# A change to a kernel

A Trainium2 kernel in raw Bass. Each change is traced through the code before it is run; then its result is given, and at the end why.

## The inputs

From the reference program:

~~~python
kernel_name = 'mk_decoder_postln_d4_seqx_r8_b44de6'
~~~

The reference program's inputs, by name, type and shape:

~~~text
x: float32 [4, 512, 128]
ctx_1024: float32 [4, 77, 128]
mask_1x1xSxS2_ik0: int32 [1, 1, 512, 77]
L0_attn_Wq: float32 [128, 128]
L0_attn_bq: float32 [128]
L0_attn_Wk: float32 [128, 128]
L0_attn_bk: float32 [128]
L0_attn_Wv: float32 [128, 128]
L0_attn_bv: float32 [128]
L0_attn_Wo: float32 [128, 128]
L0_attn_bo: float32 [128]
L0_xattn_Wk1: float32 [16, 128, 8]
L0_xattn_Wv1: float32 [16, 128, 8]
L0_xattn_Wq1: float32 [16, 128, 8]
L0_xattn_Wo1: float32 [128, 128]
L0_xattn_bo1: float32 [128]
L0_xattn_Wk2: float32 [16, 128, 8]
L0_xattn_Wv2: float32 [16, 128, 8]
L0_xattn_Wq2: float32 [16, 128, 8]
L0_xattn_Wo2: float32 [128, 128]
L0_xattn_bo2: float32 [128]
L0_xattn_Wf: float32 [128, 128]
L0_xattn_bf: float32 [128]
L0_xattn_g1: float32 [128]
L0_xattn_b1: float32 [128]
L0_xattn_g2: float32 [128]
L0_xattn_b2: float32 [128]
L0_xattn_g3: float32 [128]
L0_xattn_b3: float32 [128]
L0_ffn_w_int8: int32 [128, 128]
L0_ffn_weight_scale: float32 []
L0_ffn_bias: float32 [128]
L1_attn_Wq: float32 [128, 128]
L1_attn_bq: float32 [128]
L1_attn_Wk: float32 [128, 128]
L1_attn_bk: float32 [128]
L1_attn_Wv: float32 [128, 128]
L1_attn_bv: float32 [128]
L1_attn_Wo: float32 [128, 128]
L1_attn_bo: float32 [128]
L1_xattn_Wq: float32 [128, 128]
L1_xattn_bq: float32 [128]
L1_xattn_Wk: float32 [128, 128]
L1_xattn_bk: float32 [128]
L1_xattn_Wv: float32 [128, 128]
L1_xattn_bv: float32 [128]
L1_xattn_Wo: float32 [128, 128]
L1_xattn_bo: float32 [128]
L1_ffn_Wr: float32 [128, 8]
L1_ffn_br: float32 [8]
L1_ffn_W1: float32 [8, 128, 512]
L1_ffn_b1: float32 [8, 512]
L1_ffn_W2: float32 [8, 512, 128]
L1_ffn_b2: float32 [8, 128]
L2_attn_encoder_hidden_states: float32 [1, 256, 128]
L2_attn_scorer_logits: float32 [1, 256]
L2_attn_ln1_g: float32 [128]
L2_attn_ln1_b: float32 [128]
L2_attn_c_attn_w: float32 [128, 384]
L2_attn_c_attn_b: float32 [384]
L2_attn_attn_proj_w: float32 [128, 128]
L2_attn_attn_proj_b: float32 [128]
L2_attn_lnx_g: float32 [128]
L2_attn_lnx_b: float32 [128]
L2_attn_q_attn_w: float32 [128, 128]
L2_attn_q_attn_b: float32 [128]
L2_attn_x_kv_w: float32 [128, 256]
L2_attn_x_kv_b: float32 [256]
L2_attn_x_proj_w: float32 [128, 128]
L2_attn_x_proj_b: float32 [128]
L2_attn_ln2_g: float32 [128]
L2_attn_ln2_b: float32 [128]
L2_attn_fc_w: float32 [128, 512]
L2_attn_fc_b: float32 [512]
L2_attn_mlp_proj_w: float32 [512, 128]
L2_attn_mlp_proj_b: float32 [128]
L2_xattn_Wq: float32 [128, 128]
L2_xattn_bq: float32 [128]
L2_xattn_Wk: float32 [128, 128]
L2_xattn_bk: float32 [128]
L2_xattn_Wv: float32 [128, 128]
L2_xattn_bv: float32 [128]
L2_xattn_Wo: float32 [128, 128]
L2_xattn_bo: float32 [128]
L2_ffn_Wr: float32 [128, 16]
L2_ffn_br: float32 [16]
L2_ffn_W1: float32 [16, 128, 512]
L2_ffn_b1: float32 [16, 512]
L2_ffn_W2: float32 [16, 512, 128]
L2_ffn_b2: float32 [16, 128]
L3_attn_in_proj_weight: float32 [3072, 128]
L3_attn_in_proj_bias: float32 [3072]
L3_attn_out_proj_weight: float32 [128, 1024]
L3_attn_out_proj_bias: float32 [128]
L3_xattn_Wq: float32 [128, 128]
L3_xattn_bq: float32 [128]
L3_xattn_Wk: float32 [128, 128]
L3_xattn_bk: float32 [128]
L3_xattn_Wv: float32 [128, 128]
L3_xattn_bv: float32 [128]
L3_xattn_Wo: float32 [128, 128]
L3_xattn_bo: float32 [128]
L3_ffn_ws1: float32 [128, 128]
L3_ffn_bs1: float32 [128]
L3_ffn_ws2: float32 [128, 128]
L3_ffn_bs2: float32 [128]
L3_ffn_We1: float32 [31, 128, 128]
L3_ffn_Be1: float32 [31, 128]
L3_ffn_We2: float32 [31, 128, 128]
L3_ffn_Be2: float32 [31, 128]
L3_ffn_Wr: float32 [128, 31]
L3_ffn_br: float32 [31]
~~~

## The kernel

This version passes the check below. Parts that the changes do not touch are left out, as marked.

~~~python
from contextlib import ExitStack
import numpy as np
import concourse.bass as bass
from concourse import mybir
F32 = mybir.dt.float32
BF16 = mybir.dt.bfloat16
I32 = mybir.dt.int32
ALU = mybir.AluOpType
ACT = mybir.ActivationFunctionType
AX_X = mybir.AxisListType.X
P = 128
B, S, D = 4, 512, 128
QT = S // P
U = 2
H, DH = 16, D // 16
SC = 77
SE = 256
NB = 6
R_BIAS = NB * DH
R_MAX = R_BIAS + 3
R_END = R_MAX + 2
HG = 4
MASKED = -(2.0 ** 100)
# ... lines 24 to 26 left out
LH, LD = 16, 64
LP = LH * LD
G3 = P // B
U3 = 4
BAND = [(kt, qt) for qt in range(QT) for kt in range(max(qt - 1, 0), min(qt + 2, QT))]
PACKED = (
# ... lines 33 to 44 left out
ROWS = (
# ... lines 46 to 50 left out
def offsets(names):
    at, out = 0, {}
    for name, width in names:
        out[name] = (at, width)
        at += width
    return out, at
PACK_AT, PACK_W = offsets(PACKED)
ROW_AT, ROW_W = offsets(ROWS)
def since(eng, sem, n):
    if n > 0:
        eng.wait_ge(sem, n)
class Own:
    def __init__(self, eng, sem):
        self.eng, self.sem, self.n = eng, sem, 0
    def mark(self, ins):
        ins.then_inc(self.sem, 1)
        self.n += 1
    def wait(self):
        since(self.eng, self.sem, self.n)
class Stage:
    def __init__(self, nc, *names):
        self.nc, self.names = nc, names
    def __enter__(self):
        self.ctx = ExitStack()
        self.sems = [self.ctx.enter_context(self.nc.semaphore(n)) for n in self.names]
        self.block_ctx = ExitStack()
        self.block = self.block_ctx.enter_context(self.nc.Block())
        return self.block, *self.sems
    def __exit__(self, *e):
        self.block_ctx.__exit__(*e)
        if e[0] is None:
            numbers = sorted(s.num for s in self.sems)
            starts = [n for n in numbers if n - 1 not in numbers]
            ends = [n for n in numbers if n + 1 not in numbers]
            for first, last in zip(starts, ends):
                self.nc.gpsimd.sem_clear(range(first, last + 1))
            self.nc.all_engine_barrier()
        self.ctx.__exit__(*e)
        return False
class Attention:
    def __init__(self, name, q, kv, nk, scale, post, masks=None, rope=False, bias=None, local=False,
# ... lines 92 to 95 left out
        self.kn = min(nk, P)
        self.kt = (nk + P - 1) // P
        causal = masks == "causal"
        self.keys_of = [(t + 1) * P if causal else nk for t in range(QT)]
        self.first_q = [k * P if causal else 0 for k in range(self.kt)]
        self.mb = 1 if self.kt == 1 else 2
        self.max_steps, self.exp_steps = [], []
        for t in range(QT):
            per = min(512 // self.keys_of[t], HG)
            banks = [[(t, j) for j in range(j0, j0 + per)] for j0 in range(0, HG, per)]
            self.max_steps += [banks[b:b + self.mb] for b in range(0, len(banks), self.mb)]
        for k in range(self.kt):
            per = 512 // (S - self.first_q[k])
            self.exp_steps += [(k, range(j0, j0 + per)) for j0 in range(0, HG, per)]
def build(nc, io):
    ctx = ExitStack()
    with ctx:
        def sb(name, shape, dt=F32):
            return ctx.enter_context(nc.sbuf_tensor(name, shape, dt))
        def ps(name, shape):
            return ctx.enter_context(nc.psum_tensor(name, shape, F32))
        pack = sb("pack", [P, PACK_W])
        rows = sb("rows", [1, ROW_W])
        def col(name, a=0, b=None):
            at, width = PACK_AT[name]
            return pack[:, at + a:at + (width if b is None else b)]
        def row(name):
            at, width = ROW_AT[name]
            return rows[0:1, at:at + width]
# ... lines 125 to 146 left out
        k_parts = sb("k_parts", [P, 3, S], BF16)
        values = sb("values", [P, U, QT, H, 32])
        o_raw = sb("o_raw", [P, S])
        probs = sb("probs", [P, 2, HG, S])
        maxima = sb("maxima", [P, 4, QT, HG])
        max_parts = sb("max_parts", [P, 2, QT, 2, HG], BF16)
# ... lines 153 to 173 left out
        psE = ps("psE", [P, 2, 512])
        psA = ps("psA", [P, 512])
        psB = ps("psB", [P, 512])
        psO = psM[:, 2:4, :]
        loads = ctx.enter_context(nc.semaphore("loads"))
        loads3 = ctx.enter_context(nc.semaphore("loads3"))
        with Stage(nc, "cast", "zeroed", "halves_cast", "rolled", "own") as (block, cast, zeroed, halves_cast, rolled, own):
            mask_q_i = probs[:, 0, 0, 0:QT * SC].bitcast(I32)
            mask_k_i = probs[0:SC, 0, 1, :].bitcast(I32)
            w_q8_i = probs[:, 0, 2, 0:D].bitcast(I32)
            @block.sync
            def _(sp):
# ... lines 186 to 204 left out
            def _(pool):
                nc.gpsimd.memset(zeros_bf[:], 0.0).then_inc(cast, 1)
                nc.gpsimd.memset(k_stack[:], 1.0).then_inc(cast, 1)
                nc.gpsimd.memset(q_stack[:], 1.0).then_inc(cast, 1)
                nc.gpsimd.memset(values[:], 1.0)
                nc.gpsimd.memset(gates[:], 1.0)
                nc.gpsimd.memset(ones[:], 1.0)
# ... lines 212 to 234 left out
        def inverse_root(me, y, v):
            n = v.shape[1]
            me.mark(nc.vector.tensor_scalar(y.bitcast(I32), v.bitcast(I32), -0.5, 1597463007.0, ALU.mult, ALU.add))
            me.wait()
            for _ in range(4):
                t = newton[:, 0:n]
                me.mark(nc.vector.scalar_tensor_tensor(out=t, in0=y, scalar=-0.5, in1=y, op0=ALU.mult, op1=ALU.mult))
                me.wait()
                me.mark(nc.vector.tensor_tensor(t, t, v, ALU.mult))
                me.wait()
                me.mark(nc.vector.scalar_tensor_tensor(out=y, in0=t, scalar=1.5, in1=y, op0=ALU.add, op1=ALU.mult))
                me.wait()
# ... lines 247 to 262 left out
        def turn(pe, out, src, n=QT):
            for t in range(n):
                last = nc.tensor.transpose(out[:, t * P:(t + 1) * P], src[:, t, :], ident)
            return last
        def tokens_out(pe, out, lhsT, rhs, bias):
            for t in range(QT):
                last = nc.tensor.matmul(out[:, t * P:t * P + rhs.shape[-1]], lhsT[:, t * P:(t + 1) * P], rhs,
                                        start=True, stop=bias is None)
                if bias is not None:
                    last = nc.tensor.matmul(out[:, t * P:t * P + rhs.shape[-1]], ones[0:1, :], bias,
                                            start=False, stop=True)
            return last
        def max_mask(c, t):
            if c.masks == "causal":
                return masks_bf, 0, t * P, P
            if c.masks == "tril2" and t < 2:
                return masks_bf, 2 * P, t * P, (2 - t) * P
            if c.masks == "given":
                return ctx_mask_q, t * SC, 0, SC
            return None
        def exp_mask(c, k):
            if c.masks == "causal":
                return masks_bf, P, 0, P
            if c.masks == "tril2":
                return masks_bf, (5 - k) * P, 0, (k + 1) * P
            if c.masks == "given":
                return ctx_mask_k, 0, 0, S
            return None
        def plan(c):
            at = []
            def put(time, *item):
                at.append((time, len(at), item))
            groups = U * HG
            slot = {True: 3.6, False: 10.6 if c.masks is None else 7.5}[c.kt == 1]
            n_max = [(step, b) for step, banks in enumerate(c.max_steps) for b in range(len(banks))]
            for s in range(groups + 2):
                if s < groups:
                    for i, (step, b) in enumerate(n_max):
                        put(slot * (s + (i + 0.5) / len(n_max)), "max", s, step, b)
                    put(slot * (s + 1.02), "split", s)
                    put(slot * (s + 1.25), "rows", s)
                    put(slot * (s + 3.6), "gather", s)
                if s >= 2:
                    for i in range(len(c.exp_steps)):
                        put(slot * (s + (i + 0.6) / len(c.exp_steps)), "exp", s - 2, i)
            for n in range(U):
                t0 = -1000.0 if n == 0 else max(0.1, slot * HG * n - 36.0)
                gap = 1.9
                for i, what in enumerate(("q", "k", "v", "rq", "rk") if c.rope else ("q", "k", "v")):
                    put(t0 + gap * i, what, n)
                put(t0 + gap, "bias_rows", n)
                if n == 0:
                    put(t0 + 20.0, "k_first")
                pace = min(0.9, (slot * HG * n - t0 - 3 * gap - 0.5) / (4 * NB))
                for i in range(2 * NB):
                    put(t0 + 3 * gap + pace * i, "q_move", n, i)
                    if n:
                        put(t0 + 3 * gap + pace * (i + 2 * NB), "k_move", n, i)
                done = slot * (HG * n + 6.6)
                put(done + 0.3, "local", n)
                put(done + 1.5, "turn", n)
                put(done + 3.5, "out", n)
                put(done + 14.5, "back", n)
            at.sort()
            order, waiting, last_exp = [], [], []
            for _, _, item in at:
                order.append(item)
                if item[0] != "exp":
                    continue
                g, i = item[1:]
                waiting = [(left - 1, g1, k1) for left, g1, k1 in waiting]
                k = c.exp_steps[i][0]
                if i + 1 == len(c.exp_steps) or c.exp_steps[i + 1][0] != k:
                    waiting.append((2, g, k))
                over = (g, i) == (groups - 1, len(c.exp_steps) - 1)
                while waiting and (over or waiting[0][0] == 0):
                    _, g1, k1 = waiting.pop(0)
                    order.append(("values", g1, k1))
                    if k1 == c.kt - 1:
                        order.append(("o_copy", g1))
            return order
        def attention(c):
            nk, kn, KT, name = c.nk, c.kn, c.kt, c.name
            NM, NE = len(c.max_steps), len(c.exp_steps)
            order = plan(c)
            banks_x = [psB] + ([psM[:, 2, :], psM[:, 3, :]] if c.mb == 1 else [])
            NX = len(banks_x)
            x_use = {}
            for item in order:
                if item[0] in ("q", "k", "v", "rq", "rk", "rows", "gather", "turn", "out", "back") or (
                        item[0] == "local" and c.local):
                    x_use[item[0:2]] = len(x_use)
            QD, KD = 2 * NB, 2 * NB
            k_extra = (2 * 3 if c.bias is not None else 2 if c.zero_bias_rows else 0)
            kd_of = 16 * (KD + k_extra)
            exps_of = [sum(1 for k1, _ in c.exp_steps if k1 <= k) for k in range(KT)]
            with Stage(nc, "max_scored", "max_taken", "exp_scored", "exp_taken", "pv_done", "x_full0", "x_full1",
                       "x_full2", "x_free0", "x_free1", "x_free2", "q_split", "k_split", "k_roped", "q_moved0",
                       "q_moved1", "k_moved0", "k_moved1", "max_split", "rows_moved0", "rows_moved1", "o_copied",
                       "out_ready", "own_dve", "own_pool") as (
                           block, max_scored, max_taken, exp_scored, exp_taken, pv_done, x_full0, x_full1,
                           x_full2, x_free0, x_free1, x_free2, q_split, k_split, k_roped, q_moved0,
                           q_moved1, k_moved0, k_moved1, max_split, rows_moved0, rows_moved1, o_copied,
                           out_ready, own_dve, own_pool):
                q_moved, k_moved = [q_moved0, q_moved1], [k_moved0, k_moved1]
                rows_moved = [rows_moved0, rows_moved1]
                x_full, x_free = [x_full0, x_full1, x_full2], [x_free0, x_free1, x_free2]
                def wait_full(eng, what, i):
                    n = x_use[what, i]
                    eng.wait_ge(x_full[n % NX], n // NX + 1)
                    return banks_x[n % NX], x_free[n % NX]
                def wait_freed(eng, what, i):
                    n = x_use[what, i]
                    eng.wait_ge(x_free[n % NX], n // NX + 1)
                def pair_of(g, j):
                    return HG * (g % 2) + j
                @block.tensor
                def _(pe):
                    def bank_x(what, i):
                        n = x_use[what, i]
                        since(pe, x_free[n % NX], n // NX)
                        return banks_x[n % NX], x_full[n % NX]
                    def add_mask(view, lo, mask, opens):
                        both, at, _, wide = mask
                        for half in range(2):
                            side = 0 if 64 * half == lo else 1
                            last = nc.tensor.matmul(view, ident_bf[lo:lo + 64, side, 0:view.shape[0]],
                                                    both[lo:lo + 64, side, at:at + wide].unsqueeze(1)
                                                    .to_broadcast([64, view.shape[1], wide]),
                                                    start=opens and half == 0, stop=not opens and half == 1)
                        return last
                    def masked_heads(out, n_heads, width, lo, mask, score):
                        view = out[:, 0:n_heads * width].rearrange("p (h k) -> p h k", h=n_heads)
                        whole = mask is not None and mask[3] == width
                        if whole:
                            add_mask(view, lo, mask, True)
                        for i in range(n_heads):
                            last = score(i, out[:, i * width:(i + 1) * width], not whole, mask is None or (whole and i == n_heads - 1))
                            if mask is not None and not whole:
                                last = add_mask(view[:, i:i + 1, mask[2]:mask[2] + mask[3]], lo, mask, False)
                        return last
                    for item in order:
                        task = item[0]
                        if task == "max":
                            s, step, b = item[1:]
                            u, g = divmod(s, HG)
                            lo = 64 * (g // 2)
                            if g == 0 and step == 0 and b == 0:
                                pe.wait_ge(q_moved[u], 16 * QD)
                                pe.wait_ge(k_moved[u], kd_of)
                            n = NM * s + step
                            if b == 0:
                                since(pe, max_taken, n - 1)
                            out = psM[:, c.mb * (n % 2) + b, :]
                            heads = c.max_steps[step][b]
                            t = heads[0][0]
                            keys, mask = c.keys_of[t], max_mask(c, t)
                            last = masked_heads(
                                out, len(heads), keys, lo, mask, lambda i, to, start, stop: nc.tensor.matmul(
                                    to, q_stack[lo:lo + R_MAX, u, pair_of(g, heads[i][1]), t * P:(t + 1) * P],
                                    k_stack[lo:lo + R_MAX, u, pair_of(g, heads[i][1]), 0:keys], start=start, stop=stop))
                            if b == len(c.max_steps[step]) - 1:
                                last.then_inc(max_scored, 1)
                        elif task == "exp":
                            s, i = item[1:]
                            u, g = divmod(s, HG)
                            lo = 64 * (g // 2)
                            if i == 0:
                                pe.wait_ge(rows_moved[s % 2], 32 * (s // 2 + 1))
                            n = NE * s + i
                            since(pe, exp_taken, n - 1)
                            k, heads = c.exp_steps[i]
                            q0 = c.first_q[k]
                            width, mask = S - q0, exp_mask(c, k)
                            out = psE[0:kn, n % 2, :]
                            last = masked_heads(
                                out, len(heads), width, lo, mask, lambda i, to, start, stop: nc.tensor.matmul(
                                    to, k_stack[lo:lo + R_END, u, pair_of(g, heads[i]), k * P:k * P + kn],
                                    q_stack[lo:lo + R_END, u, pair_of(g, heads[i]), q0:S], start=start, stop=stop))
                            last.then_inc(exp_scored, 1)
                        elif task == "values":
                            s, k = item[1:]
                            u, g = divmod(s, HG)
                            pe.wait_ge(exp_taken, NE * s + exps_of[k])
                            if k == 0:
                                since(pe, o_copied, s)
                                if g == 0:
                                    wait_freed(pe, "v", u)
                            q0 = c.first_q[k]
                            for j in range(HG):
                                h = 2 * pair_of(g, j) + g // 2
                                last = nc.tensor.matmul(psA[32 * j:32 * j + 32, q0:S], values[0:kn, u, k, h, :],
                                                        probs[0:kn, (KT * s + k) % 2, j, q0:S], start=k == 0,
                                                        stop=k == KT - 1, tile_position=(0, 32 * j))
                            last.then_inc(pv_done, 1)
                        elif task == "q":
                            i = item[1]
                            out, full = bank_x("q", i)
                            nc.tensor.matmul(out[:, :], col(f"{name}_wq"), c.q(i), start=True, stop=True).then_inc(full, 1)
                        elif task == "k":
                            i = item[1]
                            out, full = bank_x("k", i)
                            nc.tensor.matmul(out[:, 0:nk], col(f"{name}_wk"), c.kv(i), start=True, stop=True)\
                                .then_inc(full, 1)
                        elif task == "v":
                            i = item[1]
                            out, full = bank_x("v", i)
                            for k in range(KT):
                                has = f"{name}_bv" in ROW_AT
                                last = nc.tensor.matmul(out[0:kn, k * D:(k + 1) * D], c.kv(i)[:, k * P:k * P + kn],
                                                        col(f"{name}_wv"), start=True, stop=not has)
                                if has:
                                    last = nc.tensor.matmul(out[0:kn, k * D:(k + 1) * D], ones[0:1, 0:kn],
                                                            row(f"{name}_bv"), start=False, stop=True)
                            last.then_inc(full, 1)
                        elif task == "rq":
                            i = item[1]
                            wait_freed(pe, "q", i)
                            out, full = bank_x("rq", i)
                            nc.tensor.matmul(out[:, :], col("rot"), q_full, start=True, stop=True).then_inc(full, 1)
                        elif task == "rk":
                            i = item[1]
                            wait_freed(pe, "k", i)
                            out, full = bank_x("rk", i)
                            nc.tensor.matmul(out[:, :], col("rot"), k_full, start=True, stop=True).then_inc(full, 1)
                        elif task == "rows":
                            s = item[1]
                            pe.wait_ge(max_split, s + 1)
                            out, full = bank_x("rows", s)
                            out = out[0:2 * HG, :].bitcast(BF16)
                            for t in range(QT):
                                last = nc.tensor.transpose(out[:, t * P:(t + 1) * P],
                                                           max_parts[:, s % 2, t].rearrange("p a j -> p (a j)"),
                                                           ident_bf[:, 0, :])
                            last.then_inc(full, 1)
                        elif task == "gather":
                            s = item[1]
                            pe.wait_ge(o_copied, s + 1)
                            out, full = bank_x("gather", s)
                            turn(pe, out, o_raw[:].rearrange("p (t n) -> p t n", n=P)).then_inc(full, 1)
                        elif task == "local" and c.local:
                            i = item[1]
                            out, full = bank_x("local", i)
                            for t in range(QT):
                                kts = [k for k, q in BAND if q == t]
                                for k in kts:
                                    at = BAND.index((k, t)) * P
                                    last = nc.tensor.matmul(out[:, t * P:(t + 1) * P], col("band", at, at + P),
                                                            values[:, i, k, :, 0:DH], start=(k == kts[0]),
                                                            stop=(k == kts[-1]))
                            last.then_inc(full, 1)
                        elif task == "turn":
                            i = item[1]
                            if c.local:
                                wait_freed(pe, "local", i)
                            else:
                                wait_freed(pe, "gather", HG * i + HG - 1)
                            out, full = bank_x("turn", i)
# ... lines 521 to 531 left out
                def move_k(eng, n, i):
                    j, hb = divmod(i, 2)
                    lo = 64 * hb + DH * j
                    part = (0, 1, 2, 0, 1, 0)[j]
                    if i == 0:
                        eng.wait_ge(k_split, n + 1)
                    eng.dma_start(k_stack[lo:lo + DH, n, :, 0:nk], k_parts[64 * hb:64 * hb + 64, part, 0:nk])\
                        .then_inc(k_moved[n], 16)
                @block.scalar
                def _(act):
                    for item in order:
                        task = item[0]
                        if task == "k":
                            i = item[1]
                            src, free = wait_full(act, "k", i)
                            since(act, k_split, i)
                            bk = col(f"{name}_bk") if f"{name}_bk" in PACK_AT else 0.0
                            nc.scalar.activation(k_full[:, 0:nk], src[:, 0:nk], ACT.Identity, bias=bk).then_inc(free, 1)
                        elif task == "v":
                            i = item[1]
                            src, free = wait_full(act, "v", i)
                            nc.scalar.copy(values[0:kn, i, 0:KT, :, 0:DH],
                                           src[0:kn, 0:KT * D].rearrange("p (k h d) -> p k h d", k=KT, h=H))\
                                .then_inc(free, 1)
                        elif task == "k_first":
                            for i in range(KD):
                                move_k(act, 0, i)
                        elif task == "exp":
                            s, i = item[1:]
                            k, heads = c.exp_steps[i]
                            n, m = NE * s + i, KT * s + k
                            since(act, pv_done, m - 1)
                            act.wait_ge(exp_scored, n + 1)
                            q0 = c.first_q[k]
                            nc.scalar.activation(probs[0:kn, m % 2, heads[0]:heads[-1] + 1, q0:S],
                                                 psE[0:kn, n % 2, 0:len(heads) * (S - q0)].rearrange(
                                                     "p (h q) -> p h q", h=len(heads)), ACT.Exp).then_inc(exp_taken, 1)
                        elif task == "rows":
# ... lines 570 to 573 left out
                        elif task == "o_copy":
                            s = item[1]
                            act.wait_ge(pv_done, KT * (s + 1))
                            if s:
                                wait_full(act, "gather", s - 1)
                            nc.scalar.copy(o_raw[:], psA[:]).then_inc(o_copied, 1)
                        elif task == "turn":
                            i = item[1]
# ... lines 582 to 585 left out
                        elif task == "back":
                            i = item[1]
                            src, free = wait_full(act, "back", i)
                            if c.post.affine:
                                g, b = (col(v) for v in c.post.affine)
                                nc.scalar.activation(c.post.dest[:, i, :], src[:, :], ACT.Identity, bias=b, scale=g)\
                                    .then_inc(free, 1)
                            else:
                                nc.scalar.copy(c.post.dest[:, i, :], src[:, :]).then_inc(free, 1)
                def split_q(dve, me):
                    me.mark(nc.vector.tensor_copy(q_parts[:, 0, :], q_full))
                    me.wait()
                    me.mark(nc.vector.tensor_tensor(q_tmp, q_full, q_parts[:, 0, :], ALU.subtract))
                    me.wait()
                    me.mark(nc.vector.tensor_copy(q_parts[:, 1, :], q_tmp))
                    me.wait()
                    nc.vector.tensor_tensor(q_parts[:, 2, :], q_tmp, q_parts[:, 1, :], ALU.subtract).then_inc(q_split, 1)
                @block.vector
                def _(dve):
                    me = Own(dve, own_dve)
                    for item in order:
                        task = item[0]
                        if task == "q":
                            i = item[1]
                            src, free = wait_full(dve, "q", i)
                            bq = col(f"{name}_bq") if f"{name}_bq" in PACK_AT else 0.0
                            nc.vector.tensor_scalar(q_full, src[:, :], bq, c.scale, ALU.add, ALU.mult).then_inc(free, 1)
                            if c.rope:
# ... lines 614 to 662 left out
                        elif task == "gather":
                            s = item[1]
                            u, g = divmod(s, HG)
                            src, free = wait_full(dve, "gather", s)
                            if u and g == 0:
                                wait_freed(dve, "turn", u - 1)
                            sums = src[:, :].rearrange("p (t h e) -> p t h e", t=QT, h=HG)
# ... lines 670 to 676 left out
                            nc.vector.tensor_tensor(dest, sums[:, :, :, 0:DH],
                                                    share.unsqueeze(3).to_broadcast([P, QT, HG, DH]), ALU.mult)\
                                .then_inc(free, 1)
                        elif task == "local" and c.local:
                            i = item[1]
                            src, free = wait_full(dve, "local", i)
# ... lines 683 to 747 left out
        def flat(ap):
            return ap.rearrange("p t d -> p (t d)")
        class Post:
            def __init__(self, run, turned, dest, affine=None):
                self.run, self.turned, self.dest, self.affine = run, turned, dest, affine
        def add_norm(dve, me, u, y, free):
            me.mark(nc.vector.tensor_tensor(flat(yt[:, u]), flat(y), flat(xt[:, u]), ALU.add))
            me.wait()
            dve.sem_inc(free, 1)
            layer_norm(me, xt[:, u], yt[:, u], 1e-5)
        def relu_add_norm(dve, me, u, y, free):
            me.mark(nc.vector.scalar_tensor_tensor(out=flat(yt[:, u]), in0=flat(y), scalar=0.0, in1=flat(xt[:, u]),
                                                   op0=ALU.max, op1=ALU.add))
            me.wait()
            dve.sem_inc(free, 1)
            layer_norm(me, yt[:, u], yt[:, u], 1e-6)
        def gain_shift(me, out, g, b):
            for t in range(QT):
                me.mark(nc.vector.tensor_tensor(out[:, t, :], out[:, t, :], col(g), ALU.mult))
            me.wait()
            for t in range(QT):
                me.mark(nc.vector.tensor_tensor(out[:, t, :], out[:, t, :], col(b), ALU.add))
            me.wait()
        def twice_norm(dve, me, u, y, free):
            me.mark(nc.vector.tensor_scalar(flat(yt[:, u]), flat(y), 0.0, 2.0, ALU.max, ALU.mult))
            me.wait()
            dve.sem_inc(free, 1)
            layer_norm(me, yt[:, u], yt[:, u], 1e-6)
            gain_shift(me, yt[:, u], "g2", "b2")
        def inner_first(dve, me, u, y, free):
            me.mark(nc.vector.tensor_tensor(flat(hres[:, u]), flat(y), flat(xt[:, u]), ALU.add))
            me.wait()
            dve.sem_inc(free, 1)
            layer_norm(me, yt[:, u], hres[:, u], 1e-5)
        def inner_second(dve, me, u, y, free):
            me.mark(nc.vector.tensor_tensor(flat(hres[:, u]), flat(y), flat(hres[:, u]), ALU.add))
            me.wait()
            dve.sem_inc(free, 1)
            layer_norm(me, yt[:, u], hres[:, u], 1e-5)
        def turn_stage(src, dest, before=None, affine=None):
            with Stage(nc, "ready", "full", "free", "own") as (block, ready, full, free, own):
                @block.vector
                def _(dve):
                    me = Own(dve, own)
                    for u in range(U):
                        if before is not None:
                            before(me, u)
                        dve.sem_inc(ready, 1)
                @block.tensor
                def _(pe):
                    for u in range(U):
                        pe.wait_ge(ready, u + 1)
                        since(pe, free, u)
                        turn(pe, psA, src[:, u]).then_inc(full, 1)
                @block.scalar
                def _(act):
                    for u in range(U):
                        act.wait_ge(full, u + 1)
                        if affine:
                            g, b = (col(v) for v in affine)
                            nc.scalar.activation(dest[:, u, :], psA[:], ACT.Identity, bias=b, scale=g).then_inc(free, 1)
                        else:
                            nc.scalar.copy(dest[:, u, :], psA[:]).then_inc(free, 1)
        def linear_stage(inT, w, bias, after, before=None):
            with Stage(nc, "ready", "a_full", "a_free", "b_full", "b_free", "done", "own") as (
# ... lines 813 to 815 left out
                def _(dve):
                    me = Own(dve, own)
                    if before is not None:
                        for u in range(U):
                            before(me, u)
                            dve.sem_inc(ready, 1)
                    for u in range(U):
                        dve.wait_ge(b_full, u + 1)
                        after(dve, me, u, psB[:].rearrange("p (t d) -> p t d", d=D), b_free)
                        dve.sem_inc(done, 1)
                @block.tensor
                def _(pe):
                    if before is not None:
                        for u in range(U):
                            pe.wait_ge(ready, u + 1)
                            since(pe, a_free, u)
                            turn(pe, psA, yt[:, u]).then_inc(a_full, 1)
                    for u in range(U):
                        if before is not None:
# ... lines 835 to 837 left out
                    for u in range(U):
                        pe.wait_ge(done, u + 1)
                        since(pe, a_free, (turns - 1) * U + u)
                        turn(pe, psA, xt[:, u]).then_inc(a_full, 1)
                @block.scalar
                def _(act):
                    for n in range(turns * U):
                        act.wait_ge(a_full, n + 1)
                        dest = xT if n >= (turns - 1) * U else inT
                        nc.scalar.copy(dest[:, n % U, :], psA[:]).then_inc(a_free, 1)
        def l0x_tail(dve, me, u, y, free):
            me.mark(nc.vector.scalar_tensor_tensor(out=flat(yt[:, u]), in0=flat(y), scalar=0.0, in1=flat(yt[:, u]),
                                                   op0=ALU.max, op1=ALU.add))
            me.wait()
            dve.sem_inc(free, 1)
            layer_norm(me, yt[:, u], yt[:, u], 1e-6)
            gain_shift(me, yt[:, u], "g3", "b3")
            me.mark(nc.vector.tensor_tensor(flat(yt[:, u]), flat(yt[:, u]), flat(xt[:, u]), ALU.add))
            me.wait()
            layer_norm(me, xt[:, u], yt[:, u], 1e-5)
# ... lines 858 to 897 left out
        def mlp_stage():
            with Stage(nc, "h_full", "h_done", "y_full", "y_free", "x_done", "a_full", "own") as (
                    block, h_full, h_done, y_full, y_free, x_done, a_full, own):
                @block.tensor
                def _(pe):
# ... lines 903 to 917 left out
                    for u in range(U):
                        pe.wait_ge(x_done, 2 * u + 1)
                        turn(pe, psA, xt[:, u]).then_inc(a_full, 1)
                        pe.wait_ge(x_done, 2 * u + 2)
                @block.scalar
                def _(act):
                    for n in range(U * FT1):
                        u, f = divmod(n, FT1)
                        act.wait_ge(h_full, n + 1)
                        nc.scalar.activation(probs[:, u % 2, f, :], psE[:, n % 2, :], ACT.Gelu_apprx_tanh,
                                             bias=col("fc_b", f, f + 1)).then_inc(h_done, 1)
                    for u in range(U):
                        act.wait_ge(a_full, u + 1)
                        nc.scalar.copy(xT[:, u, :], psA[:]).then_inc(x_done, 1)
                @block.vector
                def _(dve):
# ... lines 934 to 949 left out
            def per_token(ap):
                return ap.unsqueeze(2).to_broadcast(wide)
# ... lines 952 to 986 left out
        def moe_stage(li, n_exp, n_routed, top, ft, func, weights, per_slot, store=None,
                      residuals=1):
            b1 = f"e{li}_b1"
            J = U * n_exp
            RING = 4
            only_act = func != ACT.Relu
            def hidden_bank(n):
                if only_act:
                    return psM[:, n % 2, :]
                return (psM if n % 2 == 0 else psE)[:, n // 2 % 2, :]
            with Stage(nc, "w_loaded0", "w_loaded1", "w_loaded2", "w_loaded3", "r_full", "r_max", "r_exp", "g_ready", "b_full", "b_free", "a_full", "a_free",
# ... lines 998 to 1001 left out
                def hidden_taken(eng, n):
                    if only_act:
                        since(eng, act_h, n)
                    else:
                        since(eng, act_h, (n + 1) // 2)
                        since(eng, dve_h, n // 2)
                @block.sync
                def _(sp):
                    for n in range(J // per_slot):
                        since(sp, down, per_slot * (n - RING + 1))
                        sp.dma_start(experts[:, n % RING, :], io[weights][n % (n_exp // per_slot)])\
                            .then_inc(w_loaded[n % RING], 16)
                    if store is not None:
                        for u in range(U):
                            sp.wait_ge(x_done, u + 1)
                            sp.dma_start(store(u), xt[:, u:u + 1]).then_inc(stored, 16)
                        sp.wait_ge(stored, 16 * U)
                def w_of(j, up, f):
                    at = (j % per_slot) * 2 * ft * P + (0 if up else ft * P) + f * P
                    return experts[:, j // per_slot % RING, at:at + P]
                @block.tensor
                def _(pe):
# ... lines 1024 to 1037 left out
                    def down_proj(j):
                        hidden_taken(pe, ft * (j + 1))
                        since(pe, taken, j - 1)
                        for t in range(QT):
                            for f in range(ft):
                                last = nc.tensor.matmul(psO[:, j % 2, t * P:(t + 1) * P],
                                                        probs[:, j % 2, f, t * P:(t + 1) * P], w_of(j, False, f),
                                                        start=f == 0, stop=f == ft - 1)
                        last.then_inc(down, 1)
# ... lines 1047 to 1068 left out
                    if store is None:
                        for u in range(U):
                            pe.wait_ge(x_done, u + 1)
                            since(pe, a_free, U + u)
                            turn(pe, psA, xt[:, u]).then_inc(a_full, 1)
                def hidden(eng, j, f):
                    u, n = j // n_exp, ft * j + f
                    e = j % n_exp
                    eng.wait_ge(h_full, n + 1)
                    if f < 2:
                        since(eng, down, j - 1)
                    return probs[:, j % 2, f, :], hidden_bank(n), col(b1, e * ft + f, e * ft + f + 1)
                @block.scalar
                def _(act):
                    for u in range(U):
# ... lines 1084 to 1086 left out
                        for e in range(n_exp):
# ... lines 1088 to 1092 left out
                            if e == 0:
                                act.wait_ge(a_full, u + 1)
                                nc.scalar.copy(gatesT[0:n_exp, u, :], psA[0:n_exp, :]).then_inc(a_free, 1)
                    if store is None:
                        for u in range(U):
                            act.wait_ge(a_full, U + u + 1)
                            nc.scalar.copy(xT[:, u, :], psA[:]).then_inc(a_free, 1)
                def gated(dve, me, j):
                    u, e = divmod(j, n_exp)
                    dve.wait_ge(down, j + 1)
                    me.wait()
                    for t in range(QT):
                        last = nc.vector.scalar_tensor_tensor(out=hres[:, u, t, :], in0=psO[:, j % 2, t * P:(t + 1) * P],
                                                              scalar=gates[:, u, t, e:e + 1], in1=hres[:, u, t, :],
                                                              op0=ALU.mult, op1=ALU.add)
                        me.mark(last)
                    me.wait()
                    dve.sem_inc(taken, 1)
# ... lines 1111 to 1113 left out
                    def hidden_of(j):
                        for f in range(ft):
                            if not only_act and (ft * j + f) % 2 == 1:
                                out, src, bias = hidden(dve, j, f)
                                nc.vector.tensor_scalar(out, src, bias, 0.0, ALU.add, ALU.max).then_inc(dve_h, 1)
# ... lines 1119 to 1142 left out
        def group_attention(first):
            HB = 4
            NG = LH // HB
# ... lines 1146 to 1158 left out
            with Stage(nc, "x_in", "x_out", "b_full", "b_free", "a_full", "a_free", "s_full", "s_free", "p_ready",
# ... lines 1160 to 1163 left out
                def _(sp):
                    for w in range(U3):
                        sp.dma_start(xg[:, w, :].rearrange("p (b n) -> p b n", b=B),
                                     x_all[:, :, bass.ds(first + w * G3, G3)]).then_inc(x_in, 16)
                    for w in range(U3):
                        sp.wait_ge(a_free, 4 * (w + 1))
                        sp.dma_start(x_all[:, :, bass.ds(first + w * G3, G3)],
                                     xg[:, w, :].rearrange("p (b n) -> p b n", b=B)).then_inc(x_out, 16)
                    sp.wait_ge(x_out, 16 * U3)
                @block.tensor
                def _(pe):
                    for w in range(U3):
                        pe.wait_ge(x_in, 16 * U3)
                        x_w = xg[:, w, :]
                        since(pe, a_free, 4 * w)
                        nc.tensor.transpose(psA[:, 0:P], x_w, ident).then_inc(a_full, 1)
                        for n in range(4):
                            since(pe, b_free, 7 * w + n)
# ... lines 1182 to 1192 left out
                        def scores(g):
                            m = NG * w + g
                            pe.wait_ge(b_free, 7 * w + 4)
                            since(pe, s_free, m - 1)
                            out = psM[:, m % 2, :]
                            nc.tensor.matmul(out, ident_bf[:, 0, :], same_bf[:], start=True, stop=False)
                            for j, h in enumerate(heads_of[g]):
                                lo = LD * (h % 2)
                                last = nc.tensor.matmul(out[:, j * P:(j + 1) * P], qT3[lo:lo + LD, h // 2, :],
                                                        kT3[lo:lo + LD, h // 2, :], start=False, stop=j == HB - 1)
                            last.then_inc(s_full, 1)
                        def turned(g):
                            m = NG * w + g
                            pe.wait_ge(p_ready, m + 1)
                            since(pe, t_free, m - 1)
                            for j in range(HB):
                                last = nc.tensor.transpose(psE[:, m % 2, j * P:(j + 1) * P],
                                                           p3[:, m % 2, j * P:(j + 1) * P], ident)
                            last.then_inc(t_full, 1)
                        def pv(g):
                            m = NG * w + g
                            pe.wait_ge(t_free, m + 1)
                            pe.wait_ge(b_free, 7 * w + 6)
                            since(pe, pv_free, m - 1)
                            for j, h in enumerate(heads_of[g]):
                                last = nc.tensor.matmul(psO[:, m % 2, j * (LD + 1):(j + 1) * (LD + 1)],
                                                        pT3[:, m % 2, j * P:(j + 1) * P], v3[:, h, :],
                                                        start=True, stop=True)
                            last.then_inc(pv_full, 1)
# ... lines 1222 to 1239 left out
                        pe.wait_ge(x_done, w + 1)
                        nc.tensor.transpose(psA[:, 0:P], new_t[:, w, :], ident).then_inc(a_full, 1)
                @block.scalar
                def _(act):
                    for w in range(U3):
                        act.wait_ge(a_full, 4 * w + 1)
                        nc.scalar.copy(xg_t[:, w, :], psA[:, 0:P]).then_inc(a_free, 1)
                        def exp(g):
                            m = NG * w + g
                            act.wait_ge(shifted, m + 1)
                            nc.scalar.activation(p3[:, m % 2, :], p3[:, m % 2, :], ACT.Exp, scale=LD ** -0.5)\
                                .then_inc(p_ready, 1)
                        def keys_first(g):
                            m = NG * w + g
                            act.wait_ge(t_full, m + 1)
                            since(act, pv_full, m - 1)
                            nc.scalar.copy(pT3[:, m % 2, :], psE[:, m % 2, :]).then_inc(t_free, 1)
# ... lines 1257 to 1261 left out
                        for n in range(2):
                            act.wait_ge(a_full, 4 * w + 2 + n)
                            if n == 0:
                                since(act, b_full, 7 * w)
                            nc.scalar.copy(oT3[:, n * 512:(n + 1) * 512], psA[:]).then_inc(a_free, 1)
                        act.wait_ge(a_full, 4 * w + 4)
                        nc.scalar.copy(xg[:, w, :], psA[:, 0:P]).then_inc(a_free, 1)
                @block.vector
                def _(dve):
# ... lines 1271 to 1328 left out
        def load_units(pair):
            with Stage(nc, "in_x") as (block, in_x):
                @block.sync
                def _(sp):
                    for u in range(U):
                        b = bass.ds(pair * U + u, 1)
                        sp.dma_start(xt[:, u:u + 1], io["x"].rearrange("b (t p) d -> p b t d", p=P)[:, b])\
                            .then_inc(in_x, 16)
                        sp.dma_start(ctxT[:, u:u + 1, :], io["ctxT"][:, b, :]).then_inc(in_x, 16)
                    sp.wait_ge(in_x, 32 * U)
# ... lines 1339 to 1365 left out
                def _(sp):
                    for u in range(U):
                        sp.dma_start(x_all[:, bass.ds(pair * U + u, 1), :], xT[:, u:u + 1, :]).then_inc(kept, 16)
                    sp.wait_ge(kept, 16 * U)
        with Stage(nc, "dummy") as (block, dummy):
            @block.sync
            def _(sp):
                sp.dma_start(in_w, io["in_w"]).then_inc(loads3, 16)
                sp.dma_start(out_w, io["out_w"]).then_inc(loads3, 16)
                for n in range(2):
                    sp.dma_start(l3_bv[n], io["l3_bv"][:, n * 512:(n + 1) * 512]).then_inc(loads3, 16)
                sp.wait_ge(loads3, 16 * 4)
# ... lines 1378 to 1381 left out
            def _(pool):
                nc.gpsimd.memset(values[:], 1.0)
        with nc.Fori(0, B // U) as pair:
            with Stage(nc, "in_x", "full", "free") as (block, in_x, full, free):
                @block.sync
                def _(sp):
                    for u in range(U):
                        b = bass.ds(pair * U + u, 1)
                        sp.dma_start(xT[:, u:u + 1, :], x_all[:, b, :]).then_inc(in_x, 16)
                        sp.dma_start(ctxT[:, u:u + 1, :], io["ctxT"][:, b, :]).then_inc(in_x, 16)
                    sp.wait_ge(in_x, 32 * U)
                @block.tensor
                def _(pe):
                    pe.wait_ge(in_x, 32 * U)
                    for u in range(U):
                        since(pe, free, u)
                        turn(pe, psA, xT[:, u].rearrange("p (t n) -> p t n", n=P)).then_inc(full, 1)
                @block.scalar
                def _(act):
                    for u in range(U):
                        act.wait_ge(full, u + 1)
                        nc.scalar.copy(flat(xt[:, u]), psA[:]).then_inc(free, 1)
            attention(Attention("L3c", x_unit, ctx_unit, SC, DH ** -0.5, std))
            moe_stage(3, E3, E3 - 1, K3, 1, ACT.Gelu, "experts3", 4, residuals=2,
                      store=lambda u: io["out"].rearrange("b (t p) d -> p b t d", p=P)[:, bass.ds(pair * U + u, 1)])
def kernel(**a):
# ... lines 1408 to 1432 left out
    t["same_q"] = np.tile(same, (1, 4))
# ... lines 1434 to 1438 left out
    t["iota"] = np.tile(np.arange(32), (P, 1))
    def heads(w):
        return w.transpose(1, 0, 2).reshape(D, D)
# ... lines 1442 to 1484 left out
    def experts(w1, w2):
        n, _, hidden = w1.shape
        w2 = w2.reshape(n, hidden // P, P, D).transpose(0, 2, 1, 3).reshape(n, P, hidden)
        return np.concatenate([w1, w2], 2)
# ... lines 1489 to 1512 left out
    io = {k: nc.dram_tensor(f"{k}_dram", v.shape, mybir.dt.from_np(v.dtype), kind="ExternalInput").ap()
          for k, v in arrays.items()}
    io["out"] = nc.dram_tensor("out_dram", (B, S, D), F32, kind="ExternalOutput").ap()
# ... lines 1516 to 1519 left out
~~~

## The check

Each version is built for the chip and then run in the instruction-level simulator with its race detector on. The run must end, and the outputs must be finite and agree with the reference within bounds. A version can fail by a data race, a semaphore race, a deadlock, NaN or inf, wrong values, a read of memory that it has not written, or a refusal by the build. The simulator fills memory that was never written with NaN and refuses most reads of bytes that still belong to an earlier tile. The race detector takes semaphore waits and drains, with what follows from them, as order. Queue order serves between TensorE's matmuls and transposes, except in the row-tile case below; on another engine it does not order a compute instruction's write after an earlier compute instruction's read, whatever the distance. It also counts as data races, when nothing orders them, two engines on one PSUM bank and 32-partition quadrant, reads included; two matmuls from different row tiles of one tiling mode into one bank and quadrant; and two Pool instructions in which different Q7 cores both read or both write the same 16 partitions, the cores being counted from each operand's start partition. A wait on an engine's compute instruction covers its earlier compute instructions. Most reads of SBUF or PSUM bytes last written under another tensor's name are refused, padding included.

## Change 1, to the kernel above

~~~diff
--- before.py
+++ after.py
@@ -330,15 +330,15 @@
                 if item[0] != "exp":
                     continue
                 g, i = item[1:]
-                waiting = [(left - 1, g1, k1) for left, g1, k1 in waiting]
+                waiting = sorted((left - 1, g1, k1, half) for left, g1, k1, half in waiting)
                 k = c.exp_steps[i][0]
                 if i + 1 == len(c.exp_steps) or c.exp_steps[i + 1][0] != k:
-                    waiting.append((2, g, k))
+                    waiting += [(2, g, k, 0), (3, g, k, 1)]
                 over = (g, i) == (groups - 1, len(c.exp_steps) - 1)
                 while waiting and (over or waiting[0][0] == 0):
-                    _, g1, k1 = waiting.pop(0)
-                    order.append(("values", g1, k1))
-                    if k1 == c.kt - 1:
+                    _, g1, k1, half = waiting.pop(0)
+                    order.append(("values", g1, k1, half))
+                    if k1 == c.kt - 1 and half:
                         order.append(("o_copy", g1))
             return order
         def attention(c):
@@ -441,20 +441,23 @@
                                     q_stack[lo:lo + R_END, u, pair_of(g, heads[i]), q0:S], start=start, stop=stop))
                             last.then_inc(exp_scored, 1)
                         elif task == "values":
-                            s, k = item[1:]
+                            s, k, half = item[1:]
                             u, g = divmod(s, HG)
                             pe.wait_ge(exp_taken, NE * s + exps_of[k])
-                            if k == 0:
+                            if k == 0 and half == 0:
                                 since(pe, o_copied, s)
                                 if g == 0:
                                     wait_freed(pe, "v", u)
-                            q0 = c.first_q[k]
+                            middle = (c.first_q[k] + S) // 2
+                            q0, q1 = (middle, S) if half else (c.first_q[k], middle)
                             for j in range(HG):
                                 h = 2 * pair_of(g, j) + g // 2
-                                last = nc.tensor.matmul(psA[32 * j:32 * j + 32, q0:S], values[0:kn, u, k, h, :],
-                                                        probs[0:kn, (KT * s + k) % 2, j, q0:S], start=k == 0,
-                                                        stop=k == KT - 1, tile_position=(0, 32 * j))
-                            last.then_inc(pv_done, 1)
+                                last = nc.tensor.matmul(psA[32 * j:32 * j + 32, q0:q1], values[0:kn, u, k, h, :],
+                                                        probs[0:kn, (KT * s + k) % 2, j, q0:q1],
+                                                        start=k == 0 and half == 0,
+                                                        stop=k == KT - 1 and half == 1, tile_position=(0, 32 * j))
+                            if half:
+                                last.then_inc(pv_done, 1)
                         elif task == "q":
                             i = item[1]
                             out, full = bank_x("q", i)
~~~

### Trace

1. The hunks in order.
 - `waiting` in `plan`: entries gain `half`. The list is sorted after each decrement. Each finished k adds `(2, g, k, 0)` and `(3, g, k, 1)` in place of one entry with 2.
 - Pop loop: emits `("values", g1, k1, half)`. `("o_copy", g1)` follows only half 1 of the last k.
 - PE `values`: guards on `o_copied` and "v" only at k 0, half 0. Columns of psA and probs split at `middle`. `start` only at k 0, half 0. `stop` only at the last k, half 1. `pv_done` is incremented only by half 1.
 - No buffer, bank, semaphore or pool is added.

2. Order within `waiting`. Does an older half 1 ever get popped after a newer half 0? In the causal case the exp steps per k number 4, 4, 2, 1 (`per = 512 // (S - first_q)` = 1, 1, 2, 4), so NE = 11 and they are e0..e10.
 - k0 ends at e3: half 0 after e5, half 1 after e6.
 - k1 ends at e7: half 0 after e9, half 1 after e10.
 - k2 ends at e9: half 0 after e11, half 1 after e12.
 - k3 ends at e10: half 0 after e12, half 1 after e13.
 After e12 two entries have left 0: `(0, g, 2, 1)` and `(0, g, 3, 0)`. `sorted` puts k2 first. New entries have left 2 and 3, so they never hide a zero at the head. At the last exp, `over` flushes the list in its present order, which is also oldest first. Order is kept.

3. Written bits of psA. Is half 1 at k 0 with `start=False` a sum onto stale data? For k 0, half 0 writes columns 0:256 with start, half 1 writes 256:512 without. The Trainium skill's PSUM page says a first-flag matmul clears the bits of the whole 2 KiB bank on the quadrants written, not only of the columns written. psA is one bank of 512 fp32, and each j covers exactly quadrant j. Half 0 of all four j is issued first, so the bits of columns 256:512 are clear and half 1 overwrites. At k 1 causal, `middle` = (128+512)//2 = 320, so 128:320 and 320:512 add where k 0 set every bit. At k 3, `middle` = 448. The ranges cover first_q:S with no gap or overlap. Values are right.

4. Operands. `psA[32*j:32*j+32, q0:q1]` starts at partition 0, 32, 64 or 96, matching the tile position (0, 32j). Width is at most 256, in one bank. The row tile stays 0. The operands are legal.

5. Reuse of probs. ACT `exp` does `since(act, pv_done, m - 1)` before writing slot m % 2. `pv_done` rises on half 1, issued after half 0 of the same m, and matmuls complete in program order. So both reads of m-2 are covered. `o_copy` waits `pv_done >= KT * (s + 1)`, which also covers both halves.

6. Progress with KT = 4, causal. Can ACT's exp wait on a values task that PE reaches only after an exp blocked by `since(pe, exp_taken, n - 1)`?
 - e10 is m = 3 and needs pv_done 2, from k1 half 1 after e10. PE's e10 needs exp_taken 9, met by e0..e8, and e8 (m = 2) needs only pv_done 1.
 - e11 (m = 4) needs pv_done 3, from k2 half 1 after e12. PE's e12 needs exp_taken 11, which is e0..e10, all free to run. Then k2 half 1 gives 3, and e11 proceeds.
 - PE's e13 needs exp_taken 12, met. k3 half 1 then gives 4.
 No cycle arises.

7. Position of `o_copy` against `gather`. PE `gather` does `pe.wait_ge(o_copied, s + 1)`, so half 1 of the last k of group s must precede `gather` s in `order`, since both are on PE. `gather` s is put at slot·(s + 3.6). Group s+1's exp i is at slot·(s + 3 + (i + 0.6)/NE). Half 1 of the last k follows the third exp after the group's last, that is i = 2 of group s+1.
 - NE = 11: s + 3.24, before 3.6.
 - NE = 16 (KT = 4, not causal): s + 3.16, before.
 - NE = 4: s + 3 + 2.6/4 = s + 3.65, after 3.6.

8. Is NE = 4 used? `Attention("L3c", x_unit, ctx_unit, SC, ...)` has nk = SC = 77, so `self.kt = (77 + 127) // 128` = 1. `first_q` = [0], `per` = 512 // 512 = 1, giving four exp steps. The slot is 3.6. The lines left out of `__init__` do not alter these printed assignments.

9. Times for s = 0 in that stage:
 - exp (0,3): 3.6 · 2.9 = 10.44; adds (2,0,0,0) and (3,0,0,1).
 - exp (1,0): 3.6 · 3.15 = 11.34; left 1 and 2.
 - exp (1,1): 3.6 · 3.4 = 12.24; left 0 and 1; `values 0, 0, half 0` is emitted.
 - gather 0: 3.6 · 3.6 = 12.96.
 - exp (1,2): 3.6 · 3.65 = 13.14; only now `values 0, 0, half 1` and `o_copy 0`.
 Before the change the single entry with left 2 reached zero at exp (1,1), 12.24, ahead of gather at 12.96, so the former order worked.

10. Following the wait. PE reaches `gather` 0 and executes `pe.wait_ge(o_copied, 1)`. The only increment of `o_copied` is `nc.scalar.copy(o_raw[:], psA[:]).then_inc(o_copied, 1)`, and ACT runs it after `act.wait_ge(pv_done, KT * (s + 1))` = 1. `pv_done` comes only from half 1, which PE has queued behind the blocked gather. Half 0 increments nothing. ACT also cannot get past exp (1,2), whose score PE has not issued, and `o_copy` lies after that in ACT's order. The cycle does not depend on timing.

11. Could the final flush rescue it? The flush is at exp (7,3), 3.6 · 9.9, before gather 7 at 3.6 · 10.6, so the last group alone is fine. Groups 0 to 6 all have the inverted order, and group 0 already blocks.

12. Weighing. The written bits, column ranges, probs reuse and KT = 4 stages hold. The certain fault is in every one-tile attention, L3c included: PE waits at `gather` for a copy that needs a later PE matmul. No earlier race or wrong value was found, so the forecast is a deadlock.

Verdict before the run: it deadlocks (chance of passing: 3 in 100).

### Result

The version deadlocked.

~~~text
DeadlockException: Deadlock detected!
simulate(): machine quiescent with 12 timeline(s) still parked — deadlock:
  Core 0: PE waits for ACT, ACT waits for PE.
  The program has branches, so an instruction said to be still to come may never run.
  Core 0: PE is stuck at I-4291 (EventSemaphore, just before kernel.py:265): o_copied (Sem183) is 0 and must be >= 1. ACT I-4691 (TensorCopy, kernel.py:582) would add 1, but comes 1 instruction after I-4689, where ACT is stuck; 7 more instructions would add to it.
  Core 0: ACT is stuck at I-4689 (Activation, kernel.py:569): exp_scored (Sem164) is 6 and must be >= 7. PE I-4236 (Matmult, kernel.py:439) adds 1 on each pass of its loop, and PE is stuck in that loop at I-4291; 31 more instructions would add to it.
  Core 0: PL is stuck at I-5190 (EventSemaphore, just before kernel.py:86): barrier_Poo
~~~

## Trying a fix

Steps 9 and 10 found it: PE is held at `gather` 0 with `o_copied` 0 against 1, while ACT waits for `exp_scored` 7 with 6, the score of exp (1,2). Half 1 must again reach PE before `gather`; starting both countdowns one exp earlier supplies that and keeps the split.

~~~diff
--- before.py
+++ after.py
@@ -334,5 +334,5 @@
                 k = c.exp_steps[i][0]
                 if i + 1 == len(c.exp_steps) or c.exp_steps[i + 1][0] != k:
-                    waiting += [(2, g, k, 0), (3, g, k, 1)]
+                    waiting += [(1, g, k, 0), (2, g, k, 1)]
                 over = (g, i) == (groups - 1, len(c.exp_steps) - 1)
                 while waiting and (over or waiting[0][0] == 0):
~~~

Half 1 and `o_copy` return to two exps after their k, for s = 0 at 12.24 against `gather` at 12.96. Half 0 now makes PE wait one exp earlier, but its `exp_taken` wait needs only exps it has already scored. At causal e11, `sorted` still puts k2 half 1 before k3 half 0, so `pv_done` 3 is reachable. The remaining risk is the untested split accumulation in psA, which the deadlock may have hidden; a pass is likely. Chance of passing: 91 in 100.

The patched version passed the check.

The run confirms that the fault is cured for every attention shape the program builds and that the split accumulation in psA is accepted; the patched version was not run on a chip. The patch cures the wait cycle and keeps both halves. It gives up one exp step of slack: in every shape, except where the final flush empties the list, PE now reaches half 0 one exp sooner after its k, and half 1 no longer comes later than the old single `values` did.

## Why change 1 failed

The rule comes from the code: PE and ACT each run `order` in sequence, so a wait must not need its own engine's later work. `gather` waits for `o_copied`, so the last `values` of its group must stand before it, and `o_copy` before any item at which ACT waits for PE work behind `gather`. Before the change the single entry with left 2 protected that wait. A chip would hang too (not run): the Trainium skill's page on hangs lists unsatisfiable semaphore waits.

The trace in hindsight. The forecast was right, and by the right cause. Steps 7 and 9 decided it: half 1 at s + 3.65 against `gather` at s + 3.6. Recounted, 10.44, 11.34, 12.24, 12.96 and 13.14 all hold, and step 10 gives the cycle that the run reported.

Step 8 leans on left-out lines of `__init__` ("do not alter these printed assignments"); the two waits in the message fit four exp steps per group.

Step 12's "KT = 4 stages hold" rests on step 6, which followed the waits between ACT and PE only in the causal case; for NE = 16 step 7 checked only the place of `gather`. The patched version starts the countdowns at 1 and 2, so its pass does not test the places that step 6 traced for 2 and 3. It does bear out the written bits of step 3, for the simulator only.

To carry over. When a change delays an item in a static order shared by several engines, recompute its place against every later wait that needs it, for each shape; here the shape with the fewest exp steps per group broke.
